# A change to a kernel

A Trainium2 kernel in raw Bass. Each change is traced through the code before it is run; then its result is given, and at the end why.

## The inputs

The reference program's inputs, by name, type and shape:

~~~text
x: float32 [2, 1024, 256]
ctx_1024: float32 [2, 154, 256]
fside_BxSxS2_0: float32 [2, 1024, 154]
mask_BxSxS2_ik1: int32 [2, 1024, 154]
g_xattn: float32 [4]
g_ffn: float32 [4]
L0_xattn_projection: float32 [64, 256]
L0_ffn_shared_w1: float32 [1024, 256]
L0_ffn_shared_w2: float32 [256, 1024]
L0_ffn_experts_w1: float32 [8, 1024, 256]
L0_ffn_experts_w2: float32 [8, 256, 1024]
L0_ffn_gate_w: float32 [8, 256]
L1_xattn_wq_k: float32 [256, 256]
L1_xattn_wq_b: float32 [256]
L1_xattn_wk_k: float32 [256, 256]
L1_xattn_wk_b: float32 [256]
L1_xattn_wv_k: float32 [256, 256]
L1_xattn_wv_b: float32 [256]
L1_xattn_wo_k: float32 [256, 256]
L1_xattn_wo_b: float32 [256]
L1_ffn_Wg: float32 [8, 256]
L1_ffn_W1: float32 [8, 512, 256]
L1_ffn_W2: float32 [8, 512, 256]
L1_ffn_W3: float32 [8, 256, 512]
L2_xattn_w_sim: float32 [768]
L2_xattn_b_sim: float32 [1]
L2_xattn_W_qv: float32 [1024, 256]
L2_xattn_b_qv: float32 [256]
L2_ffn_norm_weight: float32 [256]
L2_ffn_router_w: float32 [8, 256]
L2_ffn_sw1: float32 [256, 1024]
L2_ffn_sb1: float32 [1024]
L2_ffn_sw2: float32 [1024, 256]
L2_ffn_sb2: float32 [256]
L2_ffn_ew1: float32 [8, 256, 1024]
L2_ffn_eb1: float32 [8, 1024]
L2_ffn_ew2: float32 [8, 1024, 256]
L2_ffn_eb2: float32 [8, 256]
L3_xattn_W: float32 [256, 512]
L3_xattn_b: float32 [256]
L3_ffn_router_w: float32 [256, 8]
L3_ffn_router_b: float32 [8]
L3_ffn_sw1: float32 [256, 512]
L3_ffn_sb1: float32 [512]
L3_ffn_sw2: float32 [512, 256]
L3_ffn_sb2: float32 [256]
L3_ffn_rw1: float32 [8, 256, 512]
L3_ffn_rb1: float32 [8, 512]
L3_ffn_rw2: float32 [8, 512, 256]
L3_ffn_rb2: float32 [8, 256]
~~~

## The kernel

This version passes the check below. Parts that the changes do not touch are left out, as marked.

~~~python
from contextlib import ExitStack
import numpy as np
import concourse.bass as bass
from concourse import mybir
from concourse.alu_op_type import AluOpType as ALU
F32 = mybir.dt.float32
I32 = mybir.dt.int32
U32 = mybir.dt.uint32
ACT = mybir.ActivationFunctionType
AX = mybir.AxisListType
P = 128
D = 256
DK = D // P
B = 2
S = 1024
T = B * S
NT = T // P
# ... lines 18 to 28 left out
M = 64
NEG = 1.0e9
LAYERS = 4
# ... lines 32 to 37 left out
def kernel_body(nc, a, out, xn_tokens, xn_rows, y_rows):
    with ExitStack() as ctx:
        def sb(name, shape, dt=F32):
            return ctx.enter_context(nc.sbuf_tensor(name, shape, dt))
        def sem(name):
            return ctx.enter_context(nc.semaphore(name))
        def sems(name, n=2):
            return [sem(f"{name}{k}") for k in range(n)]
        X = sb("X", [P, NT, D])
# ... lines 47 to 49 left out
        xn = sb("xn", [P, 2, D])
        xT = sb("xT", [P, 2, DK, P])
        tiles = sb("tiles", [P, 4 * D])
        ident = sb("ident", [P, P])
        ones = sb("ones", [P, P])
# ... lines 55 to 79 left out
        small = sb("small", [P, 24])
# ... lines 81 to 92 left out
        KVZ = arena[0:M, 0:B * (D + 1)].rearrange("p (b n) -> p b n", b=B)
        rfk = arena[0:KH, 1024:1280].rearrange("p (s b m) -> p s b m", s=2, b=B)
        rf = arena[0:M, 2048:2304].rearrange("p (u n) -> p u n", u=2)
        tcmp = arena[0:1, 3072 + 392:3072 + 704].rearrange("p (i e) -> p i e", e=E)
        tsum = arena[0:1, 3072 + 704:3072 + 704 + SLOT_TILES]
        projT = arena[:, 2560:2560 + DK * M].rearrange("p (k n) -> p k n", k=DK)
# ... lines 99 to 104 left out
        hcW = arena[:, 0:1024].rearrange("p (b k n) -> p b k n", b=B, k=DK)
        AT2 = arena[:, 1024:1536].rearrange("p (u n) -> p u n", u=2)
        A2 = arena[:, 1536:1536 + 2 * S2].rearrange("p (u n) -> p u n", u=2)
        hqT = arena[:, 2048:2560].rearrange("p (u n) -> p u n", u=2)
        xhT = arena[:, 2560:3072].rearrange("p (u n) -> p u n", u=2)
# ... lines 110 to 126 left out
        Wqv = misc[:, 0:2048].rearrange("p (k n) -> p k n", k=4 * DK)
        qvrow = misc[:, 2048:2304]
        W3x = misc[:, 0:1024].rearrange("p (w k n) -> p w k n", w=2, k=DK)
        rowB = misc[:, 1024:1536].rearrange("p (b n) -> p b n", b=B)
        b3row = misc[:, 1536:1792]
        csum = small[:, 0:4].rearrange("p (k b) -> p k b", k=DK)
        b2b = misc[:, 0:(E + 1) * D]
# ... lines 134 to 139 stand in the diff
        stats, std_ready = sem("stats"), sem("std_ready")
        xn_ready, t_done, xT_ready = sem("xn_ready"), sem("t_done"), sem("xT_ready")
        xn_copied = sem("xn_copied")
        x_done = sem("x_done")
        set_pe, set_act, set_v, set_pool = sem("set_pe"), sem("set_act"), sem("set_v"), sem("set_pool")
        r_done, rf_ready, o_done = sem("r_done"), sem("rf_ready"), sem("o_done")
        q_done, q_ready = sem("q_done"), sem("q_ready")
        s_done, l_ready, e_ready, p_ready = sem("s_done"), sem("l_ready"), sem("e_ready"), sem("p_ready")
        pt_done, pt_v, pt_a, pv_done = sem("pt_done"), sem("pt_v"), sem("pt_a"), sem("pv_done")
        pvh = sem("pvh")
        on_ready, ot_done, ot_ready = sem("on_ready"), sem("ot_done"), sem("ot_ready")
        side_in, neg_ready = sems("side_in"), sem("neg_ready")
        mx_ready, a_ready, an_ready, at_done, at_ready = (sem("mx_ready"), sem("a_ready"), sem("an_ready"),
                                                          sem("at_done"), sem("at_ready"))
        hq_done, hq_ready = sem("hq_done"), sem("hq_ready")
        xn_stored, lg_done, lg_used = sems("xn_stored"), sem("lg_done"), sem("lg_used")
        rt_act, rt_v, rt_pe = sem("rt_act"), sem("rt_v"), sem("rt_pe")
        pos_ready, pool_step = sem("pos_ready"), sem("pool_step")
        sc_in, sc_out = sems("sc_in"), sems("sc_out")
        xs_in, et_done, exT_ready = sems("xs_in"), sem("et_done"), sem("exT_ready")
        u_done, half_ready, h_ready, ht_done, hT_ready = (sem("u_done"), sem("half_ready"), sem("h_ready"),
# ... lines 161 to 166 stand in the diff
        mx1, route, simset, gate_in, vready = sem("mx1"), sem("route"), sem("simset"), sem("gate_in"), sem("vready")
        last_keys = sem("last_keys")
        def wait(eng, s, value):
            if type(value) is int and value <= 0:
                return
            eng.wait_ge(s, value)
        def alone(eng):
            eng.wait_ge(consts, 12)
        def alone_pool(u):
            return nc.gpsimd.tensor_tensor(junk[:, u:u + 1], ones[0:1, 0:1], ones[0:1, 0:1], ALU.mult)
        class Steps:
            def __init__(self, eng, s, count=0):
                self.eng, self.s, self.count = eng, s, count
            def then(self, ins):
                self.mark(ins)
                self.eng.wait_ge(self.s, self.count)
            def mark(self, ins):
                self.count = self.count + 1
                ins.then_inc(self.s, 1)
# ... lines 186 to 214 left out
        def expert_tiles(eng, steps, n, body, at=None, between=None):
# ... lines 216 to 233 left out
        FX = [0, 32, 64, 112]
        FX2 = 80
        FG = [16, 48, 96, 128]
# ... lines 237 to 241 left out
        def _(sp):
            sp.dma_start(X[:, :, :], a["x"].rearrange("(i p) d -> p i d", p=P)).then_inc(x_in, 16)
# ... lines 244 to 249 left out
            def weights(l):
                for k, e in enumerate(reversed(range(WSLOTS[l]))):
                    shared = SHARED[l] and e == E
                    if l:
                        sp.wait_ge(c_done, l * NT)
                        wait(sp, x_done, l * NT + k)
# ... lines 256 to 258 left out
            for l in range(LAYERS):
                def store_xn(i, u, q, b, last):
                    wait(sp, xn_ready, FG[l] + i + 1)
                    sp.dma_start(xn_tokens[bass.ds(i * P, P), :], xn[:, u, :]).then_inc(xn_stored[u], 16)
                if l == 2:
                    sp.wait_ge(x_done, (l + 1) * NT)
                    sp.dma_start(nwrow, a["nw"].partition_broadcast(P)).then_inc(xw_in, 16)
                if l >= 2:
                    sp.wait_ge(x_done, (l + 1) * NT)
# ... lines 268 to 281 left out
                def rows(i, u, q, left):
                    wait(sp, et_done, EB0[l] + i - 1 if not (type(i) is int and i < 2) else EB0[l])
# ... lines 284 to 301 left out
                if l + 1 < LAYERS:
# ... lines 303 to 308 left out
                    if l == 1:
                        sp.dma_start(Wqv, a["Wqv"]).then_inc(xw_in, 16)
                        sp.dma_start(qvrow, a["bqv"].partition_broadcast(P)).then_inc(xw_in, 16)
                    if l == 2:
                        sp.dma_start(W3x, a["W3x"]).then_inc(xw_in, 16)
# ... lines 314 to 316 left out
            sp.dma_start(out.rearrange("(i p) d -> p i d", p=P), X[:, :, :]).then_inc(out_stored, 16)
            sp.wait_ge(out_stored, 16)
        @block.gpsimd
        def _(pool):
            st = Steps(pool, pool_step)
# ... lines 322 to 330 left out
            pool.memset(ones[:, :], 1.0).then_inc(consts, 1)
# ... lines 332 to 352 left out
            for l in range(LAYERS):
# ... lines 354 to 380 left out
                    def body(i, u, q, b, last):
                        if not last:
                            load(i + 2, u, q + 1)
                        if last < 2:
                            weigh(i + 1, 1 - u, q + u, [0])
                        if not last:
                            mask(i + 2, u, q + 1)
                        if last < 2:
                            weigh(i + 1, 1 - u, q + u, [1])
# ... lines 390 to 400 left out
                def scatter(i, u, q, b, last):
                    k = l // 2
                    wait(pool, sc_out[u], 32 * (NTB * k + q))
                    pool.dma_start(xn[:, u, :], xn_tokens[bass.ds(i * P, P), :]).then_inc(sc_in[u], 16)
# ... lines 405 to 407 left out
                    for k in range(TOPK):
                        pool.indirect_dma_start(xn_rows[:, :], bass.IndirectOffsetOnAxis(ap=idx[:, u, k, :], axis=0),
                                                xn[:, u, :], None).then_inc(sc_out[u], 16)
# ... lines 411 to 414 left out
                else:
                    pool.wait_ge(xn_copied, (l + 1) // 2 * NT + (NT if l == 3 else 0))
# ... lines 417 to 428 left out
                def gather(i, u, q):
                    wait(pool, y_in[u], 32 * (NT // 4 * l + q))
                    wait(pool, c_done, l * NT + i - 3 if not (type(i) is int and i < 4) else 0)
                    places(i, u)
                    st.mark(alone_pool(2))
                    for k in range(TOPK):
                        pool.indirect_dma_start(ygat[:, u, k, :], None, y_rows[:, :],
                                                bass.IndirectOffsetOnAxis(ap=idx[:, u, k, :], axis=0)).then_inc(y_in[u], 16)
# ... lines 437 to 447 stand in the diff
            for l in range(LAYERS):
                f0 = FX[l]
                if l == 0:
                    for b in range(B):
                        for s in range(2):
                            for k in range(DK):
                                m = pe.matmul(ps[0][0:KH, (2 * b + s) * M:(2 * b + s + 1) * M],
                                              ctxT[:, k, b, s * KH:(s + 1) * KH], projT[:, k, :],
# ... lines 456 to 458 left out
                    for b in range(B):
                        for s in range(2):
                            m = pe.matmul(ps[1 + b][0:M, 0:D + 1], rfk[:, s, b, :], ctxr[:, s, b, :],
                                          start=(s == 0), stop=(s == 1))
                    m.then_inc(set_pe, 1)
                    pe.wait_ge(set_v, 1)
                    def features(i, u):
# ... lines 466 to 482 stand in the diff
                if l == 1:
                    pe.wait_ge(xw_in, 16 * 6)
# ... lines 485 to 500 left out
                    def queries(i, u):
                        wait(pe, xT_ready, f0 + i + 1)
# ... lines 503 to 507 left out
                        m.then_inc(q_done, 1)
# ... lines 509 to 519 left out
                    def turn(i, u, g):
                        if g in (0, 2, 4):
                            wait(pe, p_ready, 2 * i + (g // 2 + 1 if g < 4 else 2))
                        s_, n = copied(i, g)
                        wait(pe, s_, n)
                        for j in range(4):
                            src = PR[:, u, 4 * g + j, 0:P] if g < 4 else PL[:, u, 4 * j:4 * j + 4, :].rearrange("p h s -> p (h s)")
                            m = pe.transpose(ps[0 if g % 2 else 6][0:P if g < 4 else 4 * KR, j * P:(j + 1) * P],
                                             src, ident[:, :])
                        m.then_inc(pt_done, 1)
# ... lines 530 to 545 left out
                    def turn_out(i, u):
                        wait(pe, on_ready, i + 1)
                        for k in range(DK):
                            m = pe.transpose(ps[5][:, k * P:(k + 1) * P], obuf[:, u, k * P:(k + 1) * P], ident[:, :])
                        m.then_inc(ot_done, 1)
                    def project(i, u):
                        wait(pe, ot_ready, i + 1)
                        for k in range(DK):
# ... lines 554 to 562 stand in the diff
                    def body(i, u, q, b, last, f0=f0):
                        first = type(i) is int and i == 0
                        if last < 2:
# ... lines 566 to 572 stand in the diff
                            wait(pe, x_done, NT + i - 1)
                            queries(i + 2, u)
                        product(i, b, 0)
                        product(i, b, 1)
                        if last < 2:
                            scores(i + 1, 1 - u, (i + 1) // NTB, 1)
                        if not first:
                            wait(pe, xT_ready, f0 + i + 3 if not last else f0 + NT)
                            turn_out(i - 1, 1 - u)
                        turn(i, u, 2)
                        turn(i, u, 3)
                        product(i, b, 2)
                        if not first:
                            wait(pe, q_ready, i + 3 if not last else NT)
                            project(i - 1, 1 - u)
                        turn(i, u, 4)
                        product(i, b, 3)
                        product(i, b, 4)
                    token_tiles(pe, None, body)
                    turn_out(NT - 1, 1)
                    wait(pe, x_done, 2 * NT - 1)
                    project(NT - 1, 1)
                if l == 2:
                    pe.wait_ge(simset, 1)
# ... lines 597 to 601 left out
                    pe.wait_ge(simset, 2)
                    def similarity(i, u, b, n, used):
                        wait(pe, xT_ready, n + 1)
                        wait(pe, *used)
                        for k in range(DK):
# ... lines 607 to 616 stand in the diff
                    for b in range(B):
                        for k in range(DK):
                            for j in range(NTB):
                                i = b * NTB + j
                                m = pe.matmul(ps[6][:, 2 * b + k:2 * b + k + 1], XN[:, i, k * P:(k + 1) * P],
                                              EB[:, i:i + 1], start=(j == 0), stop=(j == NTB - 1))
                    m = pe.matmul(ps[6][:, 4:6], ones[:, :], small[:, 8:10], start=True, stop=True)
# ... lines 624 to 635 stand in the diff
                            for s in range(2):
# ... lines 637 to 663 stand in the diff
                    for b in range(B):
                        for k in range(DK):
                            m = pe.matmul(ps[6][:, b * D:(b + 1) * D], csum[:, k, b:b + 1].to_broadcast([P, P]),
# ... lines 667 to 691 stand in the diff
                pe.matmul(ps[7][:, 0:(NT + 1) * E], ones[:, :],
                          cnt[:, NT * E:].unsqueeze(1).to_broadcast([P, NT + 1, E]), start=True, stop=False)
                for i in range(NT):
                    pe.matmul(ps[7][:, (i + 1) * E:(NT + 1) * E], ones[:, :],
# ... lines 696 to 702 left out
                def take(i, u, q):
                    wait(pe, xs_in[u], 16 * (EP[l][u] + q + 1))
                    wait(pe, exT_ready, e0 + i)
                    for k in range(DK):
                        m = pe.transpose(ps[5][:, k * P:(k + 1) * P], xs[:, u, k * P:(k + 1) * P], ident[:, :])
                    m.then_inc(et_done, 1)
# ... lines 709 to 723 left out
                def turn(i, u):
                    wait(pe, h_ready, e0 + i + 1)
                    wait(pe, hT_ready, e0 + i)
                    for c in range(nh):
                        m = pe.transpose(ps[2 + c // 4][:, c % 4 * P:(c % 4 + 1) * P], h[:, u, c * P:(c + 1) * P], ident[:, :])
                    m.then_inc(ht_done, 1)
# ... lines 730 to 741 left out
                def body(i, u, q, left):
                    turn(i, u)
                    if left > 0:
                        upward(i + 1, 1 - u)
                    downward(i, u)
                    if left > 1:
                        take(i + 2, u, q + 1)
                expert_tiles(pe, None, n, body)
        @block.scalar
        def _(act):
            act.wait_ge(ctx_in, 16 * 9)
            act.activation(tg[:, :], small[:, 16:24], ACT.Tanh).then_inc(tg_ready, 1)
# ... lines 754 to 758 left out
            for l in range(LAYERS):
                std(2 * l)
                if l == 0:
                    act.wait_ge(set_pe, 1)
                    act.activation(rfk[:, :, :, :].rearrange("p s b m -> p b s m"),
                                   ps[0][0:KH, 0:4 * M].rearrange("p (b s m) -> p b s m", b=B, s=2),
                                   ACT.Exp, scale=1.0 / 16.0).then_inc(set_act, 1)
                    def expo(i, u):
                        wait(act, r_done, i + 1)
                        wait(act, o_done, i - 1)
                        act.activation(rf[:, u, :], ps[0][0:M, 0:P], ACT.Exp, scale=1.0 / 16.0).then_inc(rf_ready, 1)
                    expo(0, 0)
                    def body(i, u, q, b, last):
                        if last < 2:
                            expo(i + 1, 1 - u)
                    token_tiles(act, None, body)
                if l == 1:
# ... lines 776 to 779 left out
                    def queries(i, u):
                        wait(act, q_done, i + 1)
# ... lines 782 to 801 left out
                    def body(i, u, q, b, last):
                        copy(i, 1)
                        if not last:
                            queries(i + 2, u)
                        if last < 2:
                            expo(i + 1, 1 - u, 0)
                        copy(i, 3)
                        if last < 2:
# ... lines 810 to 822 stand in the diff
                        m = act.activation(EB[:, b * NTB:(b + 1) * NTB], MX[:, b * NTB:(b + 1) * NTB], ACT.Exp,
                                           bias=small[:, 10 + b:11 + b], scale=-1.0, accum_out=small[:, 8 + b:9 + b])
                        m.then_inc(set_act, 1)
                    def expo(i, u):
                        wait(act, s_done, 6 * NT + NT + i + 1)
                        wait(act, at_done, i - 1)
                        wait(act, simset, 3)
                        act.activation(A2[:, u, :], ps[2][:, 0:S2], ACT.Exp, bias=MX[:, i:i + 1] if type(i) is int
                                       else MX[:, bass.ds(i, 1)], accum_out=rs[:, u, 0:1]).then_inc(a_ready, 1)
                    expo(0, 0)
                    def body(i, u, q, b, last):
                        if last < 2:
                            expo(i + 1, 1 - u)
                    token_tiles(act, None, body)
                std(2 * l + 1)
                if l % 2:
                    def body(i, u, q, b, last):
                        wait(act, xn_ready, FG[l] + i + 1)
                        act.activation(XNs[:, i, :], xn[:, u, :], ACT.Copy).then_inc(xn_copied, 1)
# ... lines 842 to 847 left out
                elif l == 3:
                    act.wait_ge(route, 2)
                    act.activation(Rt[:, 136:264], Rt[:, 264:392], ACT.Exp).then_inc(rt_act, 1)
                else:
                    act.wait_ge(gate_in, l + 1)
                    act.activation(g2[:, :], g2[:, :], ACT.Exp).then_inc(rt_act, 1)
                n, e0, nh = ETILES[l], EB0[l], HID[l] // P
                def body(i, u, q, left):
                    if l == 0:
                        wait(act, u_done, e0 + i + 1)
                        wait(act, ht_done, e0 + i - 1)
                        for k in range(2):
                            m = act.activation(h[:, u, k * 512:(k + 1) * 512], ps[k][:, :], ACT.Silu)
                        m.then_inc(h_ready, 1)
                    elif l == 1:
                        wait(act, u_done, e0 + i + 1)
                        wait(act, h_ready, e0 + i - 1)
                        act.activation(h[:, u, 512:1024], ps[0][:, :], ACT.Silu).then_inc(half_ready, 1)
                    else:
                        at = i
                        e = act.value_load(etab[0:1, bass.ds(at, 1)], min_val=0, max_val=E)
                        wait(act, ht_done, e0 + i + 1)
                        wait(act, d_done, e0 + i - 1)
                        for c in range(nh):
                            m = act.activation(hT[:, u, c * P:(c + 1) * P], ps[2 + c // 4][:, c % 4 * P:(c % 4 + 1) * P],
                                               ACT.Relu if l == 2 else ACT.Gelu,
                                               bias=b1T[:, bass.ds(e * nh + c, 1)])
                        m.then_inc(hT_ready, 1)
# ... lines 876 to 879 left out
        def _(v):
            st = [Steps(v, v_step[0])]
            def then(ins):
                st[0].then(ins)
# ... lines 884 to 888 left out
            def norm(i, u, f, extra=()):
                wait(v, t_done, f - 1)
# ... lines 891 to 901 stand in the diff
            def gather_statistics(s, count):
                v.wait_ge(s, count)
# ... lines 904 to 906 left out
            for i in range(NT):
                v.bn_stats(st6[:, i, :], X[:, i, :]).then_inc(x0_stats, 1)
# ... lines 909 to 912 left out
            for l in range(LAYERS):
                if l:
                    st[0] = Steps(v, v_step[l])
                f0, tgx, tgf = FX[l], tg[:, l:l + 1], tg[:, LAYERS + l:LAYERS + l + 1]
                stp = st[0]
# ... lines 918 to 936 stand in the diff
                if l == 1:
                    for k in range(DK):
# ... lines 939 to 956 left out
                    def logits(i, u, c):
# ... lines 958 to 960 left out
                        for g in range(3):
                            n = min(3, HC - 3 * g)
                            wait(v, s_done, 6 * i + 3 * c + g + 1)
                            v.scalar_tensor_tensor(
                                PR[:, u, c * HC + 3 * g:c * HC + 3 * g + n, :],
                                ps[2 + g][:, 0:n * S2].rearrange("p (h s) -> p h s", h=n), 0.25,
                                neg[:, u, :].unsqueeze(1).to_broadcast([P, n, S2]), ALU.mult, ALU.add).then_inc(l_ready, 1)
# ... lines 968 to 976 left out
                    def final(i):
                        wait(v, o_done, NT + i + 1)
                        then(v.scalar_tensor_tensor(X[:, i, :], ps[1][:, 0:256], tgx, X[:, i, :], ALU.mult, ALU.add))
                        then(v.tensor_tensor(X[:, i, :], X[:, i, :], orow, ALU.add))
                        finish(i, x_done)
                    def turned(i, u):
                        wait(v, ot_done, i + 1)
# ... lines 984 to 992 stand in the diff
                    def body(i, u, q, b, last):
                        first = type(i) is int and i == 0
                        if not last:
                            norm(i + 2, u, f0 + i + 2).then_inc(xn_ready, 1)
                        if last < 2:
# ... lines 998 to 1004 stand in the diff
                        if not first:
                            turned(i - 1, 1 - u)
                        copy(i, 2)
                        if last < 2:
                            maxima(i + 1, 1 - u, 1)
                        copy(i, 4)
                        if not first:
                            final(i - 1)
                        else:
                            for _ in range(2):
                                stp.mark(v.engine_nop())
                        wait(v, e_ready, 2 * (i + 1))
                        then(v.reciprocal(rr[:, u, :], rs[:, u, :]))
                        wait(v, pv_done, 5 * (i + 1))
                        v.tensor_tensor(obuf[:, u, :].rearrange("p (h d) -> p h d", h=HEADS),
                                        ps[7][:, 0:D].rearrange("p (h d) -> p h d", h=HEADS),
                                        rr[:, u, :].unsqueeze(2).to_broadcast([P, HEADS, DH]), ALU.mult).then_inc(on_ready, 1)
                    token_tiles(v, stp, body)
                    turned(NT - 1, 1)
                    final(NT - 1)
                if l == 2:
                    for k in range(DK):
                        m = v.tensor_scalar(CW[:, k, :, :].rearrange("p b s -> p (b s)"),
                                            ctxT[:, k, :, :].rearrange("p b s -> p (b s)"),
                                            simw[:, 2, k:k + 1], simw[:, 0, k:k + 1], ALU.mult, ALU.add)
                    m.then_inc(simset, 1)
                    v.wait_ge(set_pe, 5)
# ... lines 1032 to 1041 stand in the diff
                    token_tiles(v, stp, body)
                    v.wait_ge(mx_ready, NT)
                    for b in range(B):
                        m = v.tensor_reduce(small[:, 4 + b:5 + b], MX[:, b * NTB:(b + 1) * NTB], AX.X, ALU.min, negate=True)
                        stp.mark(m)
                    v.wait_ge(v_step[2], stp.count)
                    v.engine_nop().then_inc(set_v, 1)
                    v.wait_ge(set_pool, 1)
                    v.tensor_scalar(small[:, 10:12], small[:, 6:8], -1.0, None, ALU.mult).then_inc(set_v, 1)
# ... lines 1051 to 1055 left out
                    v.wait_ge(v_step[2], stp.count)
                    for b in range(B):
                        for k in range(DK):
                            m = v.scalar_tensor_tensor(hcW[:, b, k, :], Wqv[:, 3 * DK + k, :], csum[:, b, k:k + 1],
                                                       Wqv[:, k, :], ALU.mult, ALU.add)
                    stp.mark(m)
                    stp.then(v.tensor_scalar(qvrow, qvrow, tgx, None, ALU.mult))
                    v.engine_nop().then_inc(simset, 1)
                    f1 = FX2
                    def soften(i, u):
                        wait(v, a_ready, i + 1)
                        then(v.reciprocal(rr[:, u, 0:1], rs[:, u, 0:1]))
                        v.tensor_scalar(A2[:, u, :], A2[:, u, :], rr[:, u, 0:1], None, ALU.mult).then_inc(an_ready, 1)
                    norm(0, 0, f1).then_inc(xn_ready, 1)
                    take(0, f1, ())
# ... lines 1071 to 1097 stand in the diff
                        for b in range(B):
                            stp.mark(v.tensor_reduce(csum[:, k, b:b + 1], ctxT[:, k, b, :], AX.X, ALU.add))
                    v.wait_ge(v_step[3], stp.count)
                    v.engine_nop().then_inc(simset, 1)
                    v.wait_ge(set_pe, 7)
                    for b in range(B):
# ... lines 1104 to 1120 stand in the diff
                g0 = FG[l]
                rstd(2 * l + 1)
                if l == 2:
# ... lines 1124 to 1129 left out
                else:
                    v.engine_nop().then_inc(rt_v, 1)
                LG = Rt[:, 136:264]
                def normg(i, u):
                    f = g0 + i
                    used = []
                    if SHARED[l]:
                        used.append((xn_stored[u], 16 * (NTB * sum(SHARED[:l]) + (i - u) // 2)))
                    if l % 2:
                        used.append((xn_copied, (l - 1) * NT + i - 1))
                    m = norm(i, u, f, used)
                    if l == 2:
                        then(m)
# ... lines 1143 to 1152 stand in the diff
                token_tiles(v, stp, body)
                v.wait_ge(lg_used, NT * (l + 1))
                sc3 = LG.rearrange("p (i e) -> p i e", e=E)
                SC = LG
                t16 = small[:, 0:16]
# ... lines 1158 to 1160 left out
                if l == 2:
                    v.engine_nop().then_inc(route, 1)
                    v.wait_ge(rt_act, 4)
                    then(v.tensor_copy(LG, Rt[:, 896:1024]))
                if l == 3:
# ... lines 1166 to 1168 left out
                    v.engine_nop().then_inc(route, 1)
# ... lines 1170 to 1186 left out
                v.engine_nop().then_inc(rt_v, 1)
                if l < 2:
                    then(v.tensor_tensor(g2[:, :], g2[:, :], g1[:, :], ALU.subtract))
                    v.engine_nop().then_inc(gate_in, 1)
# ... lines 1191 to 1217 left out
                v.engine_nop().then_inc(pos_ready, 2)
# ... lines 1219 to 1221 left out
                def take_e(i, u):
                    wait(v, et_done, e0 + i + 1)
                    wait(v, u_done, e0 + i - 1)
                    v.tensor_copy(xT[:, u, :, :].rearrange("p k n -> p (k n)"), ps[5][:, 0:D]).then_inc(exT_ready, 1)
# ... lines 1226 to 1243 left out
                def body(i, u, q, left):
# ... lines 1245 to 1255 left out
                    if shared_tiles[0]:
                        if l >= 2:
                            v.tensor_tensor(ybuf[:, u, :], ps[4][:, 0:D], b2b[:, bass.ds(e * D, D)], ALU.add).then_inc(y_sum, 1)
                            wait(v, y_sum, NT * (l - 2) + i + 1)
                            v.scalar_tensor_tensor(X[:, i, :], ybuf[:, u, :], tgf, X[:, i, :], ALU.mult,
                                                   ALU.add).then_inc(y_ready, 1)
                        else:
                            v.scalar_tensor_tensor(X[:, i, :], ps[4][:, 0:D], tgf, X[:, i, :], ALU.mult,
                                                   ALU.add).then_inc(y_ready, 1)
# ... lines 1265 to 1278 left out
                v.wait_ge(v_step[l], stp.count)
                def body(i, u, q):
                    wait(v, y_in[u], 32 * (NT // 4 * l + q + 1))
                    then(v.scalar_tensor_tensor(X[:, i, :], ygat[:, u, 0, :], col(g1, i), X[:, i, :], ALU.mult, ALU.add))
                    then(v.scalar_tensor_tensor(X[:, i, :], ygat[:, u, 1, :], col(g2, i), X[:, i, :], ALU.mult, ALU.add))
                    finish(i, c_done)
# ... lines 1285 to 1346 left out
~~~

## The check

Each version is built for the chip and then run in the instruction-level simulator with its race detector on. The run must end, and the outputs must be finite and agree with the reference within bounds. A version can fail by a data race, a semaphore race, a deadlock, NaN or inf, wrong values, a read of memory that it has not written, or a refusal by the build. The simulator fills memory that was never written with NaN and refuses most reads of bytes that still belong to an earlier tile.

## Change 1, to the kernel above

~~~diff
--- before.py
+++ after.py
@@ -134,6 +134,7 @@
         nwrow = misc[:, 2304:2560]
         CW = tiles[:, 0:DK * B * S2].rearrange("p (k b s) -> p k b s", k=DK, b=B)
         ps = [ctx.enter_context(nc.psum_tensor(f"ps{k}", [P, 512], F32)) for k in range(8)]
+        TWO, ONE = [ps[5], ps[0]], [ps[5], ps[5]]
         x_in, ctx_in, w_shared, w_in = sem("x_in"), sem("ctx_in"), sem("w_shared"), sem("w_in")
         xw_in, b2_in, pad_in, padz = sem("xw_in"), sem("b2_in"), sem("pad_in"), sem("padz")
         consts, consts_v, tg_ready = sem("consts"), sem("consts_v"), sem("tg_ready")
@@ -161,6 +162,7 @@
                                                           sem("ht_done"), sem("hT_ready"))
         d_done, y_ready, y_stored = sem("d_done"), sem("y_ready"), sems("y_stored")
         y_in, c_done = sems("y_in", 4), sem("c_done")
+        xpart_done = sem("xpart_done")
         y_sum, sc_all = sem("y_sum"), sem("sc_all")
         out_stored, x0_stats = sem("out_stored"), sem("x0_stats")
         v_step = [sem(f"v_step{l}") for l in range(LAYERS)]
@@ -437,11 +439,11 @@
                 token_quads(pool, st, gather)
         @block.tensor
         def _(pe):
-            def transpose_x(f, u):
+            def transpose_x(f, u, banks=TWO):
                 wait(pe, xn_ready, f + 1)
-                wait(pe, xT_ready, f)
+                wait(pe, xT_ready, f - 1 if banks is TWO else f)
                 for k in range(DK):
-                    m = pe.transpose(ps[5][:, k * P:(k + 1) * P], xn[:, u, k * P:(k + 1) * P], ident[:, :])
+                    m = pe.transpose(banks[u][:, k * P:(k + 1) * P], xn[:, u, k * P:(k + 1) * P], ident[:, :])
                 m.then_inc(t_done, 1)
             pe.wait_ge(consts, 12)
             pe.wait_ge(ctx_in, 16 * 9)
@@ -466,17 +468,19 @@
                         wait(pe, xT_ready, f0 + i + 1)
                         wait(pe, rf_ready, i)
                         for k in range(DK):
-                            m = pe.matmul(ps[0][0:M, 0:P], projT[:, k, :], xT[:, u, k, :],
+                            m = pe.matmul(ps[2][0:M, 0:P], projT[:, k, :], xT[:, u, k, :],
                                           start=(k == 0), stop=(k == DK - 1))
                         m.then_inc(r_done, 1)
                     transpose_x(f0, 0)
+                    transpose_x(f0 + 1, 1)
                     features(0, 0)
                     def body(i, u, q, b, last):
-                        if last < 2:
-                            transpose_x(f0 + i + 1, 1 - u)
                         wait(pe, rf_ready, i + 1)
-                        wait(pe, x_done, i)
-                        pe.matmul(ps[1][:, 0:D + 1], rf[:, u, :], KVZ[:, b, :], start=True, stop=True).then_inc(o_done, 1)
+                        wait(pe, x_done, i - 1)
+                        pe.matmul(ps[1 + 2 * u][:, 0:D + 1], rf[:, u, :], KVZ[:, b, :], start=True,
+                                  stop=True).then_inc(o_done, 1)
+                        if not last:
+                            transpose_x(f0 + i + 2, u)
                         if last < 2:
                             features(i + 1, 1 - u)
                     token_tiles(pe, None, body)
@@ -554,9 +558,9 @@
                             m = pe.matmul(ps[1][:, 0:256], oT[:, u, k * P:(k + 1) * P], qkvo[:, 3, k, :],
                                           start=(k == 0), stop=(k == DK - 1))
                         m.then_inc(o_done, 1)
-                    transpose_x(f0, 0)
+                    transpose_x(f0, 0, ONE)
                     queries(0, 0)
-                    transpose_x(f0 + 1, 1)
+                    transpose_x(f0 + 1, 1, ONE)
                     scores(0, 0, 0, 0)
                     scores(0, 0, 0, 1)
                     queries(1, 1)
@@ -566,7 +570,7 @@
                             scores(i + 1, 1 - u, (i + 1) // NTB, 0)
                         if not last:
                             wait(pe, ot_ready, i - 1)
-                            transpose_x(f0 + i + 2, u)
+                            transpose_x(f0 + i + 2, u, ONE)
                         turn(i, u, 0)
                         turn(i, u, 1)
                         if not last:
@@ -607,10 +611,11 @@
                             pe.matmul(ps[2][:, 0:S2], xT[:, u, k, :], CW[:, k, b, :], start=(k == 0), stop=False)
                         pe.matmul(ps[2][:, 0:S2], ones[0:1, :], simrow[0:1, b, :], start=False, stop=True).then_inc(s_done, 1)
                     transpose_x(f0, 0)
+                    transpose_x(f0 + 1, 1)
                     def body(i, u, q, b, last, f0=f0):
-                        if last < 2:
-                            transpose_x(f0 + i + 1, 1 - u)
                         similarity(i, u, b, f0 + i, (mx_ready, i))
+                        if not last:
+                            transpose_x(f0 + i + 2, u)
                     token_tiles(pe, None, body)
                     pe.wait_ge(set_act, 4)
                     pe.wait_ge(xn_copied, 2 * NT)
@@ -624,12 +629,13 @@
                     m.then_inc(set_pe, 1)
                     pe.wait_ge(simset, 3)
                     f1 = FX2
-                    def mix(i, u, b):
+                    def turn(i, u):
                         wait(pe, an_ready, i + 1)
                         wait(pe, at_ready, i)
                         for s in range(2):
                             m = pe.transpose(ps[3][0:KH, s * P:(s + 1) * P], A2[:, u, s * KH:(s + 1) * KH], ident[:, :])
                         m.then_inc(at_done, 1)
+                    def mix(i, u, b):
                         wait(pe, at_ready, i + 1)
                         wait(pe, hq_ready, 2 * i)
                         for k in range(DK):
@@ -637,27 +643,31 @@
                                 m = pe.matmul(ps[4][:, k * P:(k + 1) * P], ctxr[:, s, b, k * P:(k + 1) * P],
                                               AT2[0:KH, u, s * P:(s + 1) * P], start=(s == 0), stop=(s == 1))
                         m.then_inc(hq_done, 1)
-                    def project(i, u, b):
-                        wait(pe, x_done, 2 * NT + i)
-                        for k in range(DK):
-                            pe.matmul(ps[7][:, 0:D], xT[:, u, k, :], hcW[:, b, k, :], start=(k == 0), stop=False)
+                    def project_x(i, u, b):
+                        wait(pe, x_done, 2 * NT + i - 1)
+                        for k in range(DK):
+                            m = pe.matmul(ps[7 - u][:, 0:D], xT[:, u, k, :], hcW[:, b, k, :], start=(k == 0), stop=False)
+                        m.then_inc(xpart_done, 1)
+                    def project(i, u):
                         wait(pe, hq_ready, 2 * (i + 1))
                         for k in range(DK):
-                            pe.matmul(ps[7][:, 0:D], hqT[:, u, k * P:(k + 1) * P], Wqv[:, DK + k, :], start=False, stop=False)
-                        for k in range(DK):
-                            m = pe.matmul(ps[7][:, 0:D], xhT[:, u, k * P:(k + 1) * P], Wqv[:, 2 * DK + k, :],
+                            pe.matmul(ps[7 - u][:, 0:D], hqT[:, u, k * P:(k + 1) * P], Wqv[:, DK + k, :], start=False, stop=False)
+                        for k in range(DK):
+                            m = pe.matmul(ps[7 - u][:, 0:D], xhT[:, u, k * P:(k + 1) * P], Wqv[:, 2 * DK + k, :],
                                           start=False, stop=(k == DK - 1))
                         m.then_inc(o_done, 1)
                     transpose_x(f1, 0)
                     similarity(0, 0, 0, f1, (mx_ready, NT))
                     transpose_x(f1 + 1, 1)
                     def body(i, u, q, b, last, f1=f1):
+                        turn(i, u)
+                        project_x(i, u, b)
+                        mix(i, u, b)
                         if last < 2:
                             similarity(i + 1, 1 - u, (i + 1) // NTB, f1 + i + 1, (a_ready, i + 1))
-                        mix(i, u, b)
-                        project(i, u, b)
                         if not last:
                             transpose_x(f1 + i + 2, u)
+                        project(i, u)
                     token_tiles(pe, None, body)
                 if l == 3:
                     pe.wait_ge(simset, 4)
@@ -667,25 +677,29 @@
                                           W3x[:, 1, k, :], start=(k == 0), stop=(k == DK - 1))
                     m.then_inc(set_pe, 1)
                     transpose_x(f0, 0)
+                    transpose_x(f0 + 1, 1)
+                    pe.wait_ge(simset, 5)
                     def body(i, u, q, b, last, f0=f0):
-                        if last < 2:
-                            transpose_x(f0 + i + 1, 1 - u)
                         wait(pe, xT_ready, f0 + i + 1)
-                        wait(pe, x_done, 3 * NT + i)
-                        for k in range(DK):
-                            m = pe.matmul(ps[1][:, 0:D], xT[:, u, k, :], W3x[:, 0, k, :], start=(k == 0), stop=(k == DK - 1))
-                        m.then_inc(o_done, 1)
+                        wait(pe, x_done, 3 * NT + i - 1)
+                        for k in range(DK):
+                            pe.matmul(ps[1 + 2 * u][:, 0:D], xT[:, u, k, :], W3x[:, 0, k, :], start=(k == 0), stop=False)
+                        pe.matmul(ps[1 + 2 * u][:, 0:D], ones[0:1, :], rowB[0:1, b, :], start=False,
+                                  stop=True).then_inc(o_done, 1)
+                        if not last:
+                            transpose_x(f0 + i + 2, u)
                     token_tiles(pe, None, body)
                 g0 = FG[l]
                 transpose_x(g0, 0)
+                transpose_x(g0 + 1, 1)
                 def body(i, u, q, b, last, g0=g0, l=l):
-                    if last < 2:
-                        transpose_x(g0 + i + 1, 1 - u)
                     wait(pe, xT_ready, g0 + i + 1)
                     wait(pe, lg_used, l * NT + i)
                     for k in range(DK):
                         m = pe.matmul(ps[6][:, 0:E], xT[:, u, k, :], gateT[:, l, k, :], start=(k == 0), stop=(k == DK - 1))
                     m.then_inc(lg_done, 1)
+                    if not last:
+                        transpose_x(g0 + i + 2, u)
                 token_tiles(pe, None, body)
                 pe.wait_ge(rt_v, 2 * l + 2)
                 cnt = Rt[:, 0:(NT + 1) * E]
@@ -810,13 +824,9 @@
                             expo(i + 1, 1 - u, 1)
                     token_tiles(act, None, body)
                 if l == 2:
-                    def keep(i, u):
+                    def body(i, u, q, b, last):
                         wait(act, xn_ready, FX[2] + i + 1)
                         act.activation(XN[:, i, :], xn[:, u, :], ACT.Copy).then_inc(xn_copied, 1)
-                    keep(0, 0)
-                    def body(i, u, q, b, last):
-                        if last < 2:
-                            keep(i + 1, 1 - u)
                     token_tiles(act, None, body)
                     act.wait_ge(set_v, 7)
                     for b in range(B):
@@ -891,11 +901,11 @@
                 for s, k in extra:
                     wait(v, s, k)
                 return v.tensor_scalar(xn[:, u, :], X[:, i, :], MV[:, i, 0:1], col(RSTD, i), ALU.subtract, ALU.mult)
-            def take(u, f, used):
+            def take(u, f, used, banks=TWO):
                 wait(v, t_done, f + 1)
                 for s, k in used:
                     wait(v, s, k)
-                v.tensor_copy(xT[:, u, :, :].rearrange("p k n -> p (k n)"), ps[5][:, 0:D]).then_inc(xT_ready, 1)
+                v.tensor_copy(xT[:, u, :, :].rearrange("p k n -> p (k n)"), banks[u][:, 0:D]).then_inc(xT_ready, 1)
             def finish(i, s):
                 alone(v)
                 v.bn_stats(st6[:, i, :], X[:, i, :]).then_inc(s, 1)
@@ -918,19 +928,21 @@
                 rstd(2 * l)
                 if l == 0:
                     norm(0, 0, f0).then_inc(xn_ready, 1)
+                    norm(1, 1, f0 + 1).then_inc(xn_ready, 1)
                     v.wait_ge(set_pe, 2)
                     v.tensor_copy(KVZ[:, 0, :], ps[1][0:M, 0:D + 1])
                     v.tensor_copy(KVZ[:, 1, :], ps[2][0:M, 0:D + 1]).then_inc(set_v, 1)
                     take(0, f0, ())
                     def body(i, u, q, b, last):
-                        if last < 2:
-                            norm(i + 1, 1 - u, f0 + i + 1).then_inc(xn_ready, 1)
+                        if not last:
+                            norm(i + 2, u, f0 + i + 2).then_inc(xn_ready, 1)
+                        if last < 2:
                             take(1 - u, f0 + i + 1, [(r_done, i)])
                         v.wait_ge(o_done, i + 1)
-                        then(v.tensor_scalar(small[:, 12 + u:13 + u], ps[1][:, D:D + 1], 8e-6, None, ALU.add))
+                        then(v.tensor_scalar(small[:, 12 + u:13 + u], ps[1 + 2 * u][:, D:D + 1], 8e-6, None, ALU.add))
                         then(v.reciprocal(small[:, 14 + u:15 + u], small[:, 12 + u:13 + u]))
                         then(v.tensor_tensor(small[:, 12 + u:13 + u], small[:, 14 + u:15 + u], tgx, ALU.mult))
-                        st[0].then(v.scalar_tensor_tensor(X[:, i, :], ps[1][:, 0:D], small[:, 12 + u:13 + u], X[:, i, :],
+                        st[0].then(v.scalar_tensor_tensor(X[:, i, :], ps[1 + 2 * u][:, 0:D], small[:, 12 + u:13 + u], X[:, i, :],
                                                           ALU.mult, ALU.add))
                         finish(i, x_done)
                     token_tiles(v, stp, body)
@@ -984,9 +996,9 @@
                         wait(v, o_done, NT + i - 1)
                         v.tensor_copy(oT[:, u, :], ps[5][:, 0:D]).then_inc(ot_ready, 1)
                     norm(0, 0, f0).then_inc(xn_ready, 1)
-                    take(0, f0, ())
+                    take(0, f0, (), ONE)
                     norm(1, 1, f0 + 1).then_inc(xn_ready, 1)
-                    take(1, f0 + 1, ())
+                    take(1, f0 + 1, (), ONE)
                     for c in range(DK):
                         logits(0, 0, c)
                         maxima(0, 0, c)
@@ -998,7 +1010,7 @@
                             logits(i + 1, 1 - u, 0)
                         copy(i, 0)
                         if not last:
-                            take(u, f0 + i + 2, [(q_done, i + 1)])
+                            take(u, f0 + i + 2, [(q_done, i + 1)], ONE)
                         if last < 2:
                             maxima(i + 1, 1 - u, 0)
                             logits(i + 1, 1 - u, 1)
@@ -1032,10 +1044,12 @@
                     v.tensor_scalar(simrow[:, :, :].rearrange("p b s -> p (b s)"), ps[6][0:1, 0:B * S2], bsim[0:1, 0:1],
                                     None, ALU.add).then_inc(simset, 1)
                     norm(0, 0, f0).then_inc(xn_ready, 1)
+                    norm(1, 1, f0 + 1).then_inc(xn_ready, 1)
                     take(0, f0, ())
                     def body(i, u, q, b, last):
-                        if last < 2:
-                            norm(i + 1, 1 - u, f0 + i + 1, [(xn_copied, NT + i)]).then_inc(xn_ready, 1)
+                        if not last:
+                            norm(i + 2, u, f0 + i + 2, [(xn_copied, NT + i + 1)]).then_inc(xn_ready, 1)
+                        if last < 2:
                             take(1 - u, f0 + i + 1, [(s_done, 6 * NT + i)])
                         wait(v, s_done, 6 * NT + i + 1)
                         v.tensor_reduce(col(MX, i), ps[2][:, 0:S2], AX.X, ALU.max, negate=True).then_inc(mx_ready, 1)
@@ -1071,27 +1085,34 @@
                     norm(1, 1, f1 + 1).then_inc(xn_ready, 1)
                     take(1, f1 + 1, ())
                     soften(0, 0)
+                    def final(i, u):
+                        wait(v, o_done, 2 * NT + i + 1)
+                        then(v.scalar_tensor_tensor(X[:, i, :], ps[7 - u][:, 0:D], tgx, X[:, i, :], ALU.mult, ALU.add))
+                        then(v.tensor_tensor(X[:, i, :], X[:, i, :], qvrow, ALU.add))
+                        finish(i, x_done)
                     def body(i, u, q, b, last):
-                        if last < 2:
-                            soften(i + 1, 1 - u)
+                        if not last:
+                            norm(i + 2, u, f1 + i + 2).then_inc(xn_ready, 1)
                         wait(v, at_done, i + 1)
                         wait(v, hq_done, i - 1)
                         v.tensor_copy(AT2[0:KH, u, :], ps[3][0:KH, 0:D]).then_inc(at_ready, 1)
+                        if type(i) is int and i == 0:
+                            for _ in range(2):
+                                stp.mark(v.engine_nop())
+                        else:
+                            final(i - 1, 1 - u)
                         wait(v, hq_done, i + 1)
                         wait(v, o_done, 2 * NT + i - 1)
                         v.tensor_copy(hqT[:, u, :], ps[4][:, 0:D]).then_inc(hq_ready, 1)
                         wait(v, hq_ready, 2 * i + 1)
                         v.tensor_tensor(xhT[:, u, :], hqT[:, u, :], xT[:, u, :, :].rearrange("p k n -> p (k n)"),
                                         ALU.mult).then_inc(hq_ready, 1)
-                        if not last:
-                            norm(i + 2, u, f1 + i + 2).then_inc(xn_ready, 1)
-                        wait(v, o_done, 2 * NT + i + 1)
-                        then(v.scalar_tensor_tensor(X[:, i, :], ps[7][:, 0:D], tgx, X[:, i, :], ALU.mult, ALU.add))
-                        then(v.tensor_tensor(X[:, i, :], X[:, i, :], qvrow, ALU.add))
-                        finish(i, x_done)
-                        if not last:
-                            take(u, f1 + i + 2, [(o_done, 2 * NT + i + 1)])
+                        if last < 2:
+                            soften(i + 1, 1 - u)
+                        if not last:
+                            take(u, f1 + i + 2, [(xpart_done, i + 1)])
                     token_tiles(v, stp, body)
+                    final(NT - 1, 1)
                 if l == 3:
                     v.wait_ge(xw_in, 16 * 11)
                     for k in range(DK):
@@ -1104,17 +1125,17 @@
                         stp.mark(v.scalar_tensor_tensor(rowB[:, b, :], ps[6][:, b * D:(b + 1) * D], 1.0 / S2, b3row,
                                                         ALU.mult, ALU.add))
                     v.wait_ge(v_step[3], stp.count)
-                    stp.then(v.tensor_scalar(rowB[:, :, :].rearrange("p b n -> p (b n)"),
-                                             rowB[:, :, :].rearrange("p b n -> p (b n)"), tgx, None, ALU.mult))
+                    v.engine_nop().then_inc(simset, 1)
                     norm(0, 0, f0).then_inc(xn_ready, 1)
+                    norm(1, 1, f0 + 1).then_inc(xn_ready, 1)
                     take(0, f0, ())
                     def body(i, u, q, b, last):
-                        if last < 2:
-                            norm(i + 1, 1 - u, f0 + i + 1).then_inc(xn_ready, 1)
+                        if not last:
+                            norm(i + 2, u, f0 + i + 2).then_inc(xn_ready, 1)
+                        if last < 2:
                             take(1 - u, f0 + i + 1, [(o_done, 3 * NT + i)])
                         wait(v, o_done, 3 * NT + i + 1)
-                        then(v.scalar_tensor_tensor(X[:, i, :], ps[1][:, 0:D], tgx, X[:, i, :], ALU.mult, ALU.add))
-                        then(v.tensor_tensor(X[:, i, :], X[:, i, :], rowB[:, b, :], ALU.add))
+                        then(v.scalar_tensor_tensor(X[:, i, :], ps[1 + 2 * u][:, 0:D], tgx, X[:, i, :], ALU.mult, ALU.add))
                         finish(i, x_done)
                     token_tiles(v, stp, body)
                 gather_statistics(x_done, (l + 1) * NT)
@@ -1143,10 +1164,12 @@
                         m = v.tensor_tensor(xn[:, u, :], xn[:, u, :], nwrow, ALU.mult)
                     m.then_inc(xn_ready, 1)
                 normg(0, 0)
+                normg(1, 1)
                 take(0, g0, ())
                 def body(i, u, q, b, last):
+                    if not last:
+                        normg(i + 2, u)
                     if last < 2:
-                        normg(i + 1, 1 - u)
                         take(1 - u, g0 + i + 1, [(lg_done, l * NT + i)])
                     wait(v, lg_done, l * NT + i + 1)
                     m = v.tensor_copy(LG[:, bass.ds(i * E, E)], ps[6][:, 0:E]).then_inc(lg_used, 1)
~~~

### Trace

1. Diff in order, what each hunk alters.
 - Bank lists `TWO = [ps[5], ps[0]]` and `ONE = [ps[5], ps[5]]`; new semaphore `xpart_done`.
 - `transpose_x` writes `banks[u]` and waits `xT_ready` at `f - 1` for TWO.
 - Layer 0 PE: `features` writes `ps[2]`; output goes to `ps[1 + 2 * u]`; `x_done` wait loosened to `i - 1`; transposes run two tiles ahead.
 - Layer 1: ONE is passed everywhere.
 - Layer 2: transposes two ahead; `mix` split into `turn` and `mix`; `project` split into `project_x` and `project`, on `ps[7 - u]`.
 - Layer 3: `rowB` added by a matmul with `ones`; bank `ps[1 + 2 * u]`; wait on `simset` 5.
 - Gate phase: transposes two ahead.
 - ACT: `keep` of layer 2 folded into its body.
 - Vector: `take` reads `banks[u]`; layers 0, 2, 3 and the gate phase normalise two ahead; layer 2 gains `final`; layer 3 drops the `tgx` scaling of `rowB`.

2. Does `transpose_x` with TWO overwrite an unread bank? Tile f writes `banks[u]`, last filled by f-2. `xT_ready >= f-1` means takes 0 to f-2 are complete. For f=3 the wait is 2, so takes 0 and 1 are done and `ps[0]` is free. `xn[u]` is guarded by `wait(v, t_done, f - 1)`: f=2 needs transposes 0 done. The numbering is contiguous (0, 16, 32, 48, 64, 80, 96, 112, 128), with even starts. Closed inside TWO phases.

3. Does ONE to TWO at f=48 leak? Transpose 48 waits `xT_ready` 47, while take 47 reads `ps[5]`. Between them stands `project(NT - 1, 1)`, which waits `ot_ready` 16; Vector issues `turned(NT - 1, 1)` after take 47, and the copy in it reads `ps[5]`. Vector is strict FIFO by the Trainium skill's PSUM page, so that increment follows take 47. Closed.

4. Layer 0: who reads the new bank of `features`? PE now writes `pe.matmul(ps[2][0:M, 0:P], projT[:, k, :], xT[:, u, k, :], ...)` and increments `r_done`. The consumer is ACT: `act.activation(rf[:, u, :], ps[0][0:M, 0:P], ACT.Exp, scale=1.0 / 16.0)`. That line is printed in the kernel and no hunk touches it; the ACT hunk starts only in layer 2. So the exponential reads `ps[0]`, and nothing printed reads `ps[2]` as features.

5. What lies in `ps[0]` then? PE order: `transpose_x(0, 0)` to `ps[5]`, `transpose_x(1, 1)` to `ps[0][:, 0:256]`, then `features(0, 0)`, `r_done` 1.
 - Trip 0: expo(0) waits `r_done` 1. Matmuls complete in program order by the skill's TensorE page, so `ps[0]` holds the transpose of tile 1. rf[0] becomes exp(xn of tile 1 / 16), not exp(projection of tile 0 / 16).
 - Trip 1: expo(1) waits `r_done` 2; `ps[0]` still holds tile 1.
 - Middle trip i=7: PE issues transpose 9 to `ps[0]` in body 7, then features(8); expo(8) reads tile 9.
 - Last: body 13 puts tile 15 in `ps[0]`; expo(14) and expo(15) read it.
 All 64 by 128 values are written and finite, near 1, so neither NaN nor an unwritten read follows.

6. Does a write to `ps[0]` race with that stray read? Transpose 3 is issued in body 1 after `wait(pe, rf_ready, 2)`, so expo(1) has finished. Transpose 5 comes after `rf_ready` 4, so expo(3) has finished. Transpose 17 comes after `rf_ready` 16. Every PE write is ordered both before and after the ACT reads.

7. Do reads meet? take(1) on Vector reads `ps[0]` after `t_done` 2 with `r_done` 0 skipped; expo(0) reads `ps[0]` after `r_done` 1. Nothing orders them, likewise take(3) with expo(2). The skill's PSUM page counts two engines reading one bank and quadrant at once as a collision. Whether the race detector treats two reads so is not shown; it remains a possible B.

8. Remaining layer 0 banks: `ps[2]` was read for `KVZ`, and PE waits `set_v` 1 before features. Output bank `ps[1 + 2 * u]` for tile i is reused from i-2; `x_done >= i-1` covers it. take(i+1) waits `r_done` i, so features of tile i-1 has read the slot. Closed.

9. Layer 2, second half. Body 0: PE turn(0) needs `an_ready` 1 from the early soften; project_x(0) waits 2*NT-1, met; mix(0) waits `at_ready` 1, which Vector gives without needing later PE work. similarity(1) needs take 81, done beforehand, and `a_ready` 1. Vector then waits `hq_done` 1, gives `hq_ready` 2, softens tile 1 after expo(1), and takes tile 2 after `xpart_done` 1. project(0) follows. Body 1: final(0) waits `o_done` 2*NT+1, already issued. At i=15, project_x waits `x_done` 2*NT+14, given by final(13). No cycle. take(i+2) overwrites xT[u] after project_x(i), the last PE reader; the xhT read is earlier on Vector, with the wait of `then` in soften(i+1) between the two. The tile-0 nops match the two steps of `final`.

10. Layer 2, first half: norm(i+2) waits `xn_copied` NT+i+1, so tile i has been copied. Closed.

11. Layer 3: `simset` reaches 1, 2, 3, 4 by earlier lines and 5 by the new nop after the `v_step[3]` wait, so `rowB` is written first. The sum tgx*(product + rowB) equals the old two-term form. `ones[0:1, :]` against `rowB[0:1, b, :]` has K=1 and N=256, within one bank. Closed.

12. Gate phase: normg(i+2) waits `xn_copied` (l-1)*NT+i+1 and the matching `xn_stored` count, covering tile i. PE's last body waits `xT_ready` g0+16 before experts can reuse `ps[0]`. Closed.

13. Weighing: step 5 is certain on every schedule. Layer 0 attention is computed from the wrong tile's normalised inputs, so X differs from the reference, and routing downstream carries the difference on. Step 7 is a lesser chance, because it needs the detector to count read against read. No deadlock was found. The forecast is finite, wrong values, with a bank conflict as second choice.

Verdict before the run: it gives wrong values (chance of passing: 3 in 100).

### Result

The version failed with a data race.

~~~text
PsumBankConflict: PSUM bank conflict (core 0): Activation READ(ps0) and the earlier DVE READ(ps0) both use PSUM bank 0, partitions 0-31, and nothing orders them: the earlier instruction is DVE instruction #40 and engine Activation is only synchronized with DVE instructions through #38.
Prior Instruction I-9365 : DVE TensorCopy wait:S[t_done]>=2 out=[dt.float32@xT_set+256:[[512, 128], [1, 256]]] in=[dt.float32@ps0_set:[[512, 128], [1, 256]]]  update:S[xT_ready]++1
Current Instruction I-7739 : ACT Activation wait:S[r_done]>=1 out=[dt.float32@arena_set+2048:[[4096, 64], [1, 128]]] in=[dt.float32@ps0_set:[[512, 64], [1, 128]], 0, 0.0625, 0] func=ActivationFunctionType.Exp  update:S[rf_ready]++1
~~~

## Trying a fix

Steps 4 and 7 found this fault. The ACT READ(ps0), waiting `r_done` >= 1, is the unchanged layer 0 `expo(0, 0)`; DVE instruction #40, waiting `t_done` >= 2, is `take` of tile 1. The exponential must read `ps[2]`, where the change puts `features`.

~~~diff
--- before.py
+++ after.py
@@ -781,5 +781,5 @@
                         wait(act, r_done, i + 1)
                         wait(act, o_done, i - 1)
-                        act.activation(rf[:, u, :], ps[0][0:M, 0:P], ACT.Exp, scale=1.0 / 16.0).then_inc(rf_ready, 1)
+                        act.activation(rf[:, u, :], ps[2][0:M, 0:P], ACT.Exp, scale=1.0 / 16.0).then_inc(rf_ready, 1)
                     expo(0, 0)
                     def body(i, u, q, b, last):
~~~

The exponential then reads the projection, and in the layer 0 token loop only transposes and `take` use `ps[0]`. The Vector read of `ps[2]` for `KVZ` precedes `set_v` 1, hence `features` and `r_done`; each later `features` waits `rf_ready`, so `ps[2]` stays ordered. No count changes. The remaining risk is a fault in layers 1 to 3, or at a phase border in left-out lines, that this early stop hid. Chance of passing: 86 in 100.

The patched version passed the check.

The run confirms that the exponential belongs on `ps[2]`, with `features`; the patched version was not run on a chip. The patch cures the fault: `expo` now reads the projection, and no layer 0 `expo` shares a bank with `take`. It adds no wait and gives up no part of the change. The feared later fault did not show in the check, and the printed code shows no second place to mend.

## Why change 1 failed

The deciding rule is in the message, and the Trainium skill's PSUM page has it too: two engines on one bank and quadrant conflict, reads against reads included. Before the change the layer 0 `take` read `ps[5]` and `expo` read `ps[0]`, so these two reads needed no order.

A run on a chip would go wrong too: overlapping ScalarE and VectorE reads raise `PSUM_COLLISION` and mostly return wrong data, and `expo` exponentiates the wrong values regardless of timing.

The trace in hindsight. Step 13 went wrong, and step 7 stopped short. Step 7 found the exact pair, take(1) and expo(0), and said rightly that nothing orders it, then left it open with "Whether the race detector treats two reads so is not shown". Step 13 ranked it "a lesser chance". Its "the wrong tile's normalised inputs" fits only the even tiles: in the order of step 5 each odd tile's `expo` reads its own tile, unprojected.

The result counts the PSUM bank conflict as a data race, and the PSUM page cited in step 7 measures ScalarE-read with VectorE-read as a collision in 20 of 20 executes. The missing order could be read from `wait(v, t_done, f + 1)` and `wait(act, r_done, i + 1)`, so the conflict stood in the printed program in trip 0. Wrong values are compared only with the outputs, after that.

Steps 4 and 5 hold in substance: the stale `ps[0]` in `expo` would also give wrong values, though the failing version was not run to completion. Step 3 closes the ONE to TWO change for `ps[5]` alone; it does not test `ps[0]`, which transpose 49 writes after layer 1's `turn`. The patched version passed with that border unchanged.

To carry over. When a change moves a matmul's output to another PSUM bank and hands the old bank to other work, follow every reader of the old bank on each engine, and count two unordered reads by ScalarE and VectorE of one bank and quadrant as a conflict that comes before any comparison of values.
